# A change to a kernel

A Trainium2 kernel in raw Bass. Each change is traced through the code before it is run; then its result is given, and at the end why.

## The inputs

From the reference program:

~~~python
kernel_name = 'mk_xattn_ffn_d1_seqx_r8_465f9f'
~~~

The reference program's inputs, by name, type and shape:

~~~text
x: float32 [32, 64, 512]
ctx_4096: float32 [32, 64, 512]
L0_xattn_Wq: float32 [512, 4096]
L0_xattn_bq: float32 [4096]
L0_xattn_Wkv: float32 [512, 2048]
L0_xattn_bkv: float32 [2048]
L0_xattn_Wo: float32 [4096, 512]
L0_xattn_bo: float32 [512]
L0_ffn_router_w: float32 [8, 512]
L0_ffn_router_b: float32 [8]
L0_ffn_A: float32 [8, 16, 512]
L0_ffn_Bm: float32 [8, 512, 16]
~~~

## The kernel

This version passes the check below. Parts that the changes do not touch are left out, as marked.

~~~python
from contextlib import ExitStack
from itertools import count
import concourse.bass as bass
import concourse.mybir as mybir
F32 = mybir.dt.float32
F32R = mybir.dt.float32r
ACT = mybir.ActivationFunctionType
ALU = mybir.AluOpType
AX = mybir.AxisListType.X
P = 128
B, L, D = 32, 64, 512
NH, NKV, HD = 32, 8, 128
G = NH // NKV
KC = D // P
TOK = B * L
TILES = TOK // P
UTOK = 512
UNITS = TOK // UTOK
NU = NKV * UNITS
UB = UTOK // L
UT = UTOK // P
HP = G // 2
KVH = D // HD
CHUNKS = 2 * NKV // KVH // 2
PARTS = 2
PTILES = TILES // PARTS
STEPS = PARTS * CHUNKS
E, R = 8, 16
ER = E * R
FN = ER + E
ETILES = 8
EBATCHES = TILES // ETILES
ATT_SCALE = 1.0 / float(HD) ** 0.5
LN_EPS = 1e-5
LORA_SCALE = 8.0 / R
SKIP = -3.0e38
SLOTS = 3
LN_STEPS = 10
UNIT_TASKS = G + UT
def parse(line):
    return [(w.rstrip("0123456789"), int(w[1:])) if w[-1].isdigit() else (w,) for w in line.split()]
TENSOR_TAIL = parse(
    "A router f0 PV f1 Bm f2 W0 f3 D0 f4 D1 f5 D2 f6 D3 f7 D4 D5 D6 D7 W1 W2 W3 f8 f9 H0 D8 f10 D9 f11 e0 e1 D10 "
    "D11 e2 f12 e3 D12 f13 e4 D13 f14 e5 D14 f15 e6 D15 e7 H1 e8 e9 e10 e11 e12 e13 e14 e15")
VECTOR_TAIL = parse(
    "PV A router f0 n2 O f1 n3 Bm f2 n4 W0 f3 n5 f4 n6 f5 n7 f6 n8 f7 n9 R0 W1 G0 f8 n10 f9 n11 W2 H0 W3 f10 f11 "
    "e0 e1 S12 n12 n13 e2 f12 n14 e3 f13 n15 e4 f14 e5 f15 e6 e7 R1 G1 H1 e8 e9 e10 e11 e12 e13 e14 e15")
SCALAR_TAIL = parse("PV A router f0 O f1 Bm f2 f3 f4 f5 f6 f7 G0 f8 f9 H0 f10 f11 f12 f13 f14 f15 G1 H1")
def start_order():
    order = [("c", 0), ("c", 1), ("c", 2), ("c", 3)]
    for j in range(STEPS):
        part, chunk = j // CHUNKS, j % CHUNKS
        for t in range(PTILES):
            order.append(("V", j, t))
            if j == 0 and t == 0:
                order.append(("bias",))
            if chunk == 0 and t < 4:
                order.append(("c", part * PTILES + 4 + t))
            if t >= 4:
                order.append(("x", 4 * j + t - 4))
        for b in range(PTILES // 4):
            for k in range(KVH):
                order.append(("K", j, b, k))
                if b == 1 and chunk == CHUNKS - 1 and part + 1 < PARTS:
                    order.append(("c", (part + 1) * PTILES + k))
    return order
def start_vector_order(order):
    after = {}
    for j in range(STEPS):
        after["V", j, 1] = [("S", 4 * j)]
        first = ("c", j // CHUNKS * PTILES + 7) if j % CHUNKS == 0 else ("V", j, 3)
        after[first] = [("n", 4 * j), ("n", 4 * j + 1)]
        after["x", 4 * j] = [("n", 4 * j + 2)]
        after["x", 4 * j + 1] = [("n", 4 * j + 3)]
    steps = []
    for name in order:
        steps += [name] + after.get(name, [])
    return steps
def build(nc, x, ctx_in, wq, bq, wkv, bkv, wo, bo, router_w, router_b, A, Bm, out, keys_dram, values_dram):
    ctx = ExitStack()
    with ctx:
        def sb(name, shape, dt=F32):
            return ctx.enter_context(nc.sbuf_tensor(name, shape, dt))
        def sem(name):
            return ctx.enter_context(nc.semaphore(name))
# ... lines 86 to 95 left out
        rb_bc = sb("rb_bc", [P, E])
# ... lines 97 to 99 left out
        xT_h, xT_l = sb("xT_h", [P, KC, TOK], F32R), sb("xT_l", [P, KC, TOK], F32R)
# ... lines 101 to 105 left out
        oT_h, oT_l = sb("oT_h", [P, G, UTOK], F32R), sb("oT_l", [P, G, UTOK], F32R)
        cT = [tuple(q.rearrange("p b h l -> p (b h l)").rearrange("p (c n) -> p c n", c=KC) for q in (qT_h, qT_l)),
              (oT_h, oT_l)]
        (fw_h, bm_h), (fw_l, bm_l) = (
            (m[:, 0:KC * FN].rearrange("p (c n) -> p c n", c=KC), m[:, KC * FN:KC * FN + D])
            for m in (q.rearrange("p b h l -> p (b h l)") for q in (qT_h, qT_l)))
# ... lines 112 to 120 left out
        lg, lg2, sel1, sel2, mark = (
            s_mem[:, 2 * D + i * ETILES * E:2 * D + (i + 1) * ETILES * E].rearrange("p (t e) -> p t e", e=E)
            for i in range(5))
        m1, m2, top, diff, gate1, gate2 = (
            s_mem[:, 2 * D + 5 * ETILES * E + i * ETILES:2 * D + 5 * ETILES * E + (i + 1) * ETILES] for i in range(6))
        low_or_x = sb("low_or_x", [P, 2 * D])
        s_lo = low_or_x.rearrange("p (n l) -> p n l", l=L)
        xn = low_or_x.rearrange("p (t d) -> p t d", d=D)
        row_max = sb("row_max", [P, UB * HP])
        row_sum = sb("row_sum", [P, UB * HP])
        row_inv = sb("row_inv", [P, UB * HP])
        pT = sb("pT", [P, UB, HP, P], F32R)
        stats = sb("stats", [P, TILES, 6])
        mean, apart = sb("mean", [P, TILES]), sb("apart", [P, 4])
        rstd = sb("rstd", [P, TILES])
        exponent = sb("exponent", [P, 4])
        hwT_h, hwT_l = (o.rearrange("p h n -> p (h n)")[:, 0:ETILES * P] for o in (oT_h, oT_l))
        ring = ctx.enter_context(nc.psum_tensor("ring", [P, 2, 512], F32))
        att = ctx.enter_context(nc.psum_tensor("att", [P, 4, 512], F32))
        turn = ctx.enter_context(nc.psum_tensor("turn", [P, 2, 512], F32))
        att_s = att.rearrange("p n (b k l) -> p (n b) k l", k=2, l=L)
        att_o = att.rearrange("p n (b h l) -> p n b h l", b=2, h=G)
        att_f = att.rearrange("p n (t f) -> p (n t) f", t=2)
        bias_loaded, small_loaded, bc_loaded = sem("bias_loaded"), sem("small_loaded"), sem("bc_loaded")
        ident_cleared, ident_ready, const_ready = sem("ident_cleared"), sem("ident_ready"), sem("const_ready")
        w_loaded, wo_loaded, k_loaded, v_loaded = sem("w_loaded"), sem("wo_loaded"), sem("k_loaded"), sem("v_loaded")
        x_loaded = [sem(f"x_loaded{t}") for t in range(TILES)]
        c_loaded = [sem(f"c_loaded{t}") for t in range(PTILES)]
        kv_stored = [sem(f"kv_stored{t}") for t in range(SLOTS)]
        out_stored = sem("out_stored")
        ring_filled, tile_filled, scores_filled = sem("ring_filled"), sem("tile_filled"), sem("scores_filled")
        p_turned, o_filled = sem("p_turned"), sem("o_filled")
        experts_filled, hw_turned = sem("experts_filled"), sem("hw_turned")
        small_high, x_high, q_high, k_high = sem("small_high"), sem("x_high"), sem("q_high"), sem("k_high")
        s_lo_copied, exp_done = sem("s_lo_copied"), sem("exp_done")
        v_high, p_high, o_high = sem("v_high"), sem("p_high"), sem("o_high")
        w_high, wo_high = sem("w_high"), sem("wo_high")
        gate_exp, hw_high = sem("gate_exp"), sem("hw_high")
        ring_emptied, tile_emptied = sem("ring_emptied"), sem("tile_emptied")
        s_added, max_done = sem("s_added"), sem("max_done")
        sum_done, inv_done = sem("sum_done"), sem("inv_done")
        p_low, o_low, hw_low = sem("p_low"), sem("o_low"), sem("hw_low")
        ln_step, xn_ready, router_step, hw_ready = sem("ln_step"), sem("xn_ready"), sem("router_step"), sem("hw_ready")
# ... lines 164 to 166 left out
        START = start_order()
        ring_start = [name for name in START if name[0] not in ("c", "x")]
        ring_tail = [name for name in TENSOR_TAIL if name[0] in ("A", "router", "Bm", "W", "e")]
        pos = {name: n for n, name in enumerate(ring_start)}
        FIRST_UNIT = len(ring_start)
        TAIL_TASKS = FIRST_UNIT + G + UNIT_TASKS * (NU - 1)
        pos.update({name: TAIL_TASKS + n for n, name in enumerate(ring_tail)})
        def q_task(u, h):
            return FIRST_UNIT + h if isinstance(u, int) and u == 0 else FIRST_UNIT + G + UNIT_TASKS * (u - 1) + h
        def out_task(u, i):
            return FIRST_UNIT + G + UNIT_TASKS * (u - 1) + G + i
        def q_slot(u, h):
            return (FIRST_UNIT + h) % 2
        def out_slot(i):
            return out_task(1, i) % 2
        tile_no = {name: n for n, name in enumerate(name for name in START + TENSOR_TAIL if name[0] in "cxf")}
        norm_order = [name for name in START + TENSOR_TAIL if name[0] in "xf"]
        norm_no = {name: n for n, name in enumerate(norm_order)}
        batches = [("x", t) for t in range(0, TILES, 4)] + [("f", t) for t in range(0, TILES, 4)]
        kv_order = [name for name in START if name[0] in "KV"]
        kv_no = {name: m for m, name in enumerate(kv_order)}
        kv_value = []
        for m, name in enumerate(kv_order):
            kv_value.append((kv_value[m - SLOTS] if m >= SLOTS else 0) + (32 if name[0] == "V" else 16))
        def turned_tile(name):
            kind, t = name
            if kind != "c":
                return xT_h[:, :, t * P:(t + 1) * P], xT_l[:, :, t * P:(t + 1) * P]
            return tuple(part[:, :, (t % 4) * P:(t % 4 + 1) * P] for part in cT[t % PTILES // 4])
        block = ctx.enter_context(nc.Block())
        @block.sync
        def _(sp):
            def load_w(step, src, col):
                if not isinstance(step, int) or step > 0:
                    sp.wait_ge(wo_low, step * KC)
                sp.dma_start(raw[:], src[:, :, bass.ds(col, D)]).then_inc(w_loaded, 16)
            def load_wo(step, src):
                sp.wait_ge(w_low, step * KC + KC)
                sp.dma_start(raw[:], src).then_inc(wo_loaded, 16)
            def load_c(t):
                if t >= PTILES:
                    sp.wait_ge(tile_filled, tile_no["c", t - PTILES] + 1)
                sp.dma_start(c_stage[:, t % PTILES, :], c_rows[t * P:(t + 1) * P, :]).then_inc(c_loaded[t % PTILES], 16)
            def load_x(t):
                sp.dma_start(y[:, t, :], x_rows[t * P:(t + 1) * P, :]).then_inc(x_loaded[t], 16)
            def store_kv(name):
                m = kv_no[name]
                sp.wait_ge(ring_emptied, pos[name] + 1)
                part, chunk = name[1] // CHUNKS, name[1] % CHUNKS
                if name[0] == "V":
                    for i in range(2):
                        sp.dma_start(values_v[:, chunk * KVH:(chunk + 1) * KVH, 2 * (part * PTILES + name[2]) + i, :],
                                     kv_stage[i * L:(i + 1) * L, m % SLOTS, :].rearrange("p (g d) -> p g d", d=HD)
                                     ).then_inc(kv_stored[m % SLOTS], 16)
                else:
                    r0, c0 = (chunk * KVH + name[3]) * HD, (part * (PTILES // 4) + name[2]) * UTOK
                    sp.dma_start(keys_dram[r0:r0 + HD, c0:c0 + UTOK], kv_stage[:, m % SLOTS, :]).then_inc(kv_stored[m % SLOTS], 16)
            def values_weights(step):
                load_w(step, wkv_v, NKV * HD + step % CHUNKS * D)
# ... lines 226 to 234 left out
            for t in range(4):
                load_x(t)
            sp.dma_start(bo_bc, bo.rearrange("(a d) -> a d", a=1).broadcast_to([P, D])).then_inc(bc_loaded, 16)
            sp.dma_start(rb_bc[:], router_b.rearrange("(a d) -> a d", a=1).broadcast_to([P, E])).then_inc(bc_loaded, 16)
            for name in START:
                if name[0] in "KV":
                    if name[0] == "V" and name[2] == 0:
                        load_wo(name[1], wkv_v[:, :, name[1] % CHUNKS * D:(name[1] % CHUNKS + 1) * D])
                    if name == ("V", 0, 0):
                        sp.wait_ge(ring_filled, pos["bias",] + 1)
                        for t in range(4, TILES - PTILES):
                            load_x(t)
# ... lines 247 to 257 left out
                if name in (("K", 1, 1, 3), ("V", 2, 4)):
                    last = 11 if name[0] == "K" else 15
                    sp.wait_ge(tile_filled, tile_no["c", last] + 1)
                    for t in range(last - 3, last + 1):
                        load_x(t)
            def unit(g, T, first):
                step, u = STEPS + g, g * UNITS + T
                if first:
                    sp.wait_ge(resid_ready, TILES)
                    m = kv_no["K", 0, 0, 0]
                    sp.wait_ge(kv_stored[m % SLOTS], kv_value[m])
# ... lines 269 to 277 left out
                if T == 2 and isinstance(g, int) and g == NKV - 1:
# ... lines 279 to 281 left out
                    for c in range(KC):
                        sp.dma_start(bm_rows.rearrange("p (c e r) -> p c e r", c=KC, e=E)[:, c],
                                     Bm[:, c * P:(c + 1) * P, :].rearrange("e p r -> p e r")).then_inc(small_loaded, 16)
                elif T == 2:
                    load_w(step + 1, wq_v, (g + 1) * (G * HD))
                if first:
                    sp.wait_ge(ring_emptied, pos["V", STEPS - 1, PTILES - 1] + 1)
                    for m in range(SLOTS):
                        m += kv_no["V", 0, 3]
# ... lines 291 to 304 left out
            for t in range(TILES):
                sp.wait_ge(ring_emptied, pos["e", t] + 1)
                sp.dma_start(out_rows[t * P:(t + 1) * P, :], y[:, t, :]).then_inc(out_stored, 16)
            sp.wait_ge(out_stored, 16 * TILES)
        @block.gpsimd
        def _(pool):
# ... lines 311 to 318 left out
            pool.wait_ge(const_ready, 2)
            def low(dst, src, high_part):
                return nc.gpsimd.tensor_tensor(dst, src, high_part.bitcast(F32), ALU.subtract)
            def split_w(step, c):
                pool.wait_ge(w_high, step * KC + c + 1)
                low(w_l[:, c, :], raw[:, c, :], w_h[:, c, :]).then_inc(w_low, 1)
            def split_wo(step):
                for c in range(KC):
                    pool.wait_ge(wo_high, step * KC + c + 1)
                    low(wo_l[:, c, :], raw[:, c, :], wo_h[:, c, :]).then_inc(wo_low, 1)
            def shift(u, c):
                blocks = slice(c * UB, (c + 1) * UB)
                pool.wait_ge(max_done, u * 2 + c + 1)
                nc.gpsimd.tensor_tensor(s[:, blocks, :], s[:, blocks, :],
                                        row_max[:, blocks].unsqueeze(2).broadcast_to([P, UB, L]),
                                        ALU.subtract).then_inc(shifted, 1)
            def normalise(u, c):
                blocks = slice(c * UB, (c + 1) * UB)
                pool.wait_ge(inv_done, u * 2 + c + 1)
                nc.gpsimd.tensor_tensor(s[:, blocks, :], s[:, blocks, :],
                                        row_inv[:, blocks].unsqueeze(2).broadcast_to([P, UB, L]),
                                        ALU.mult).then_inc(probs_ready, 1)
            def root(kind, t0):
                pool.wait_ge(var_ready, batches.index((kind, t0)) + 1)
                nc.gpsimd.tensor_tensor(rstd[:, t0:t0 + 4], rstd[:, t0:t0 + 4], exponent[:],
                                        ALU.pow).then_inc(rstd_ready, 1)
            def unit(g, T, first):
# ... lines 346 to 349 left out
                pool.wait_ge(k_high, u + 1)
                low(kT[:, 1], k_raw[:], kT[:, 0]).then_inc(k_low, 1)
                pool.wait_ge(v_high, u + 1)
                low(v_l[:], v_raw[:], v_h[:]).then_inc(v_low, 1)
                if last_group and T >= 2:
                    root("f", 4 * (T - 2))
# ... lines 356 to 366 left out
            for j in range(STEPS):
# ... lines 368 to 371 left out
                for t in range(4 * j, 4 * j + 4):
                    pool.wait_ge(xn_ready, norm_no["x", t] + 1)
                    nc.gpsimd.tensor_tensor(y[:, t, :], y[:, t, :], bo_bc, ALU.add).then_inc(resid_ready, 1)
                for c in range(KC):
                    split_w(j + 1, c)
# ... lines 377 to 387 left out
        def _(act):
            def high(dst, src, bias_ap=None):
                if bias_ap is None:
                    return nc.scalar.activation(dst, src, ACT.Copy)
                return nc.scalar.activation(dst, src, ACT.Identity, bias=bias_ap)
            def split_w(step, c):
                if c == 0:
                    act.wait_ge(w_loaded, step * 16 + 16)
                high(w_h[:, c, :], raw[:, c, :]).then_inc(w_high, 1)
            def split_wo(step):
                act.wait_ge(wo_loaded, step * 16 + 16)
                for c in range(KC):
                    high(wo_h[:, c, :], raw[:, c, :]).then_inc(wo_high, 1)
            def tile_high(name):
                n = tile_no[name]
                act.wait_ge(tile_filled, n + 1)
                high(turned_tile(name)[0], turn[:, n % 2, :].rearrange("p (c n) -> p c n", c=KC)).then_inc(x_high, 1)
            def query_high(u, h):
                act.wait_ge(ring_filled, q_task(u, h) + 1)
                high(qT_h[:, :, h, :], ring[:, q_slot(u, h), :].rearrange("p (b l) -> p b l", l=L),
                     g_bias[:, h:h + 1]).then_inc(q_high, 1)
            def probs_high(u):
                for c in range(2):
                    act.wait_ge(p_turned, u * 2 - 1 + c)
                    t_c = turn[:, c, :].rearrange("p (b q) -> p b q", q=P)
                    high(pT[0:L, 4 * c:4 * c + 4, 0, :], t_c[0:L])
                    high(pT[L:P, 4 * c:4 * c + 4, 1, :], t_c[L:P]).then_inc(p_high, 1)
            def outputs_high(u):
                for j in range(4):
                    act.wait_ge(o_filled, u * 4 - 3 + j)
                    high(oT_h.rearrange("p h (n b l) -> p n b h l", b=2, l=L)[:, j], att_o[:, j]).then_inc(o_high, 1)
            def unit(g, T, first):
                step, u = STEPS + g, g * UNITS + T
# ... lines 421 to 424 left out
                if T == 0:
                    act.wait_ge(bias_ready, g + 1)
                query_high(u, 0)
                if T == 1:
                    if not second:
                        act.wait_ge(ring_filled, out_task(u - 1, UT - 1) + 1)
                    split_wo(step)
                if second:
# ... lines 433 to 436 left out
                if not second:
                    query_high(u, 1)
                act.wait_ge(k_loaded, u * 16 + 16)
                high(kT[:, 0], k_raw[:]).then_inc(k_high, 1)
                query_high(u, 2)
                act.wait_ge(v_loaded, u * 32 + 32)
                high(v_h[:], v_raw[:]).then_inc(v_high, 1)
                query_high(u, 3)
                for c in range(2):
                    act.wait_ge(scores_filled, u * 4 + 2 * c + 2)
                    blocks = slice(c * UB, (c + 1) * UB)
                    act.copy(s_lo[:, blocks, :], att_s[:, blocks, 1, :]).then_inc(s_lo_copied, 1)
                for c in range(2):
                    blocks = slice(c * UB, (c + 1) * UB)
                    act.wait_ge(shifted, u * 2 + c + 1)
                    nc.scalar.activation(s[:, blocks, :], s[:, blocks, :], ACT.Exp, scale=ATT_SCALE).then_inc(exp_done, 1)
                    if T == UNITS - 1 and not last_group:
                        split_w(step + 1, 2 * c)
                        split_w(step + 1, 2 * c + 1)
            for name in START:
# ... lines 457 to 462 left out
                elif name[0] == "V" and name[2] == 2:
                    if name[1] > 0:
                        act.wait_ge(ring_filled, pos["K", name[1] - 1, 1, KVH - 1] + 1)
                    split_wo(name[1])
                elif name[0] == "K" and name[2:] == (0, 0):
                    act.wait_ge(ring_filled, n)
                    for c in range(KC):
                        split_w(name[1] + 1, c)
# ... lines 471 to 478 left out
            for name in SCALAR_TAIL:
# ... lines 480 to 486 left out
                elif kind == "A":
                    act.wait_ge(ring_filled, n + 1)
                    high(fw_h[:, :, 0:ER], ring[:, n % 2, :].rearrange("p (c n) -> p c n", c=KC)).then_inc(small_high, 1)
                elif kind == "router":
                    act.wait_ge(ring_filled, n + 1)
                    high(fw_h[:, :, ER:FN], ring[:, n % 2, 0:KC * E].rearrange("p (c n) -> p c n", c=KC)).then_inc(small_high, 1)
                elif kind == "Bm":
                    act.wait_ge(ring_filled, n + 1)
                    high(bm_h, ring[:, n % 2, :]).then_inc(small_high, 1)
                elif kind == "G":
                    act.wait_ge(gate_diff, name[1] + 1)
                    nc.scalar.activation(diff, diff, ACT.Exp).then_inc(gate_exp, 1)
                else:
                    for c in range(2):
                        act.wait_ge(hw_turned, name[1] * 2 + c + 1)
                        if name[1] > 0:
                            act.wait_ge(ring_filled, pos["e", name[1] * ETILES - 1] + 1)
                        high(hwT_h[:, c * 512:(c + 1) * 512], turn[:, c, :]).then_inc(hw_high, 1)
        @block.vector
        def _(dve):
            def low(dst, src, high_part):
                return nc.vector.tensor_tensor(dst, src, high_part.bitcast(F32), ALU.subtract)
            def tile_low(name):
                hi, lo = turned_tile(name)
                n = tile_no[name]
                dve.wait_ge(x_high, n + 1)
                low(lo, turn[:, n % 2, :].rearrange("p (c n) -> p c n", c=KC), hi).then_inc(tile_emptied, 1)
            def keys_or_values(name):
                m, n = kv_no[name], pos[name]
                if m == 0:
                    dve.wait_ge(bias_loaded, 48)
                if m >= SLOTS:
                    dve.wait_ge(kv_stored[m % SLOTS], kv_value[m - SLOTS])
                dve.wait_ge(ring_filled, n + 1)
                chunk = name[1] % CHUNKS
                if name[0] == "V":
# ... lines 523 to 529 left out
            def ln_stats(kind, t0):
                for t in range(t0, t0 + 4):
                    tile_stats(kind, t)
                ln_combine(kind, t0)
            def tile_stats(kind, t):
                t0 = t // 4 * 4
                if kind == "f":
                    last = pos["W", 3] if t0 == TILES - 4 else out_task((NKV - 1) * UNITS + t0 // UT + 1, UT - 1)
                    dve.wait_ge(ring_emptied, last - 3 + t % 4 + 1)
                else:
                    dve.wait_ge(x_loaded[t], 16)
                nc.vector.bn_stats(stats[:, t, :], y[:, t, :]).then_inc(ln_step, 1)
            def ln_combine(kind, t0):
# ... lines 543 to 545 left out
                sq_e, sq_o = stats[:, four, 2], stats[:, four, 5]
                nc.vector.tensor_tensor(mean[:, four], mean_e, mean_o, ALU.add).then_inc(ln_step, 1)
                nc.vector.tensor_tensor(apart[:], mean_e, mean_o, ALU.subtract).then_inc(ln_step, 1)
                nc.vector.tensor_tensor(rstd[:, four], sq_e, sq_o, ALU.add).then_inc(ln_step, 1)
                dve.wait_ge(ln_step, done + 7)
                nc.vector.tensor_scalar(mean[:, four], mean[:, four], 0.5, None, ALU.mult).then_inc(ln_step, 1)
                nc.vector.tensor_tensor(apart[:], apart[:], apart[:], ALU.mult).then_inc(ln_step, 1)
                nc.vector.tensor_scalar(rstd[:, four], rstd[:, four], 1.0 / D, LN_EPS, ALU.mult,
                                        ALU.add).then_inc(ln_step, 1)
                dve.wait_ge(ln_step, done + 10)
                nc.vector.scalar_tensor_tensor(out=rstd[:, four], in0=apart[:], scalar=0.25, in1=rstd[:, four],
                                               op0=ALU.mult, op1=ALU.add).then_inc(var_ready, 1)
            def ln_tile(kind, t):
                n = norm_no[kind, t]
                if t % 4 == 0:
                    dve.wait_ge(rstd_ready, batches.index((kind, t)) + 1)
                if n >= 2:
                    dve.wait_ge(tile_filled, tile_no[norm_order[n - 2]] + 1)
                nc.vector.tensor_scalar(xn[:, n % 2, :], y[:, t, :], mean[:, t:t + 1], rstd[:, t:t + 1],
                                        ALU.subtract, ALU.mult).then_inc(xn_ready, 1)
            def s_max(u, c):
                blocks = slice(c * UB, (c + 1) * UB)
                dve.wait_ge(s_lo_copied, u * 2 + c + 1)
                nc.vector.tensor_tensor(s[:, blocks, :], att_s[:, blocks, 0, :], s_lo[:, blocks, :], ALU.add).then_inc(s_added, 1)
                dve.wait_ge(s_added, u * 2 + c + 1)
                nc.vector.tensor_reduce(row_max[:, blocks], s[:, blocks, :], AX, ALU.max).then_inc(max_done, 1)
            def s_sum(u, c):
                blocks = slice(c * UB, (c + 1) * UB)
                dve.wait_ge(exp_done, u * 2 + c + 1)
                nc.vector.tensor_reduce(row_sum[:, blocks], s[:, blocks, :], AX, ALU.add).then_inc(sum_done, 1)
                dve.wait_ge(sum_done, u * 2 + c + 1)
                nc.vector.reciprocal(row_inv[:, blocks], row_sum[:, blocks]).then_inc(inv_done, 1)
            def add_to_y(n, slot, t):
                dve.wait_ge(ring_filled, n + 1)
                nc.vector.tensor_tensor(y[:, t, :], ring[:, slot, :], y[:, t, :], ALU.add).then_inc(ring_emptied, 1)
            def query_low(u, h):
                dve.wait_ge(q_high, u * G + h + 1)
                nc.vector.scalar_tensor_tensor(
                    out=qT_l[:, :, h, :], in0=ring[:, q_slot(u, h), :].rearrange("p (b l) -> p b l", l=L),
                    scalar=g_bias[:, h:h + 1], in1=qT_h[:, :, h, :].bitcast(F32),
                    op0=ALU.add, op1=ALU.subtract).then_inc(ring_emptied, 1)
            def probs_low(u):
                for c in range(2):
                    dve.wait_ge(p_high, u * 2 - 1 + c)
                    t_c = turn[:, c, :].rearrange("p (b q) -> p b q", q=P)
                    b_c = slice(4 * c, 4 * c + 4)
                    low(pT[L:P, b_c, 0, :], t_c[0:L], pT[0:L, b_c, 0, :])
                    low(pT[0:L, b_c, 1, :], t_c[L:P], pT[L:P, b_c, 1, :]).then_inc(p_low, 1)
            def outputs_low(u):
                for j in range(4):
                    dve.wait_ge(o_high, u * 4 - 3 + j)
                    oh, ol = (o.rearrange("p h (n b l) -> p n b h l", b=2, l=L)[:, j] for o in (oT_h, oT_l))
                    low(ol, att_o[:, j], oh).then_inc(o_low, 1)
            def unit(g, T, first):
                u, T_prev = g * UNITS + T, (T + UNITS - 1) % UNITS
                def add_out(i):
                    if not first:
                        add_to_y(out_task(u, i), out_slot(i), T_prev * UT + i)
# ... lines 604 to 610 left out
                if second:
                    dve.wait_ge(resid_ready, TILES)
                    probs_low(u)
                    query_low(u, 1)
# ... lines 615 to 640 left out
                if last:
                    tile_stats("f", TILES - 5)
                    ln_combine("f", TILES - 8)
            steps = count(1)
            def chain(ins):
                ins.then_inc(router_step, 1)
                dve.wait_ge(router_step, next(steps))
            def over(v):
                return v.unsqueeze(2).broadcast_to([P, ETILES, E])
            def first_max(values, peak, sel):
                chain(nc.vector.tensor_reduce(peak, values, AX, ALU.max))
                chain(nc.vector.tensor_tensor(mark, values, over(peak), ALU.is_ge))
                chain(nc.vector.tensor_tensor(mark, mark, rev[:].unsqueeze(1).broadcast_to([P, ETILES, E]), ALU.mult))
                chain(nc.vector.tensor_reduce(top, mark, AX, ALU.max))
                chain(nc.vector.tensor_tensor(sel, mark, over(top), ALU.is_equal))
            def router_choice(batch):
                dve.wait_ge(experts_filled, (batch + 1) * ETILES)
                chain(nc.vector.tensor_tensor(lg, att_f[:, :, ER:FN], rb_bc[:].unsqueeze(1).broadcast_to([P, ETILES, E]), ALU.add))
                first_max(lg, m1, sel1)
                chain(nc.vector.scalar_tensor_tensor(out=lg2, in0=sel1, scalar=SKIP, in1=lg, op0=ALU.mult, op1=ALU.add))
                first_max(lg2, m2, sel2)
                nc.vector.tensor_tensor(diff, m2, m1, ALU.subtract).then_inc(gate_diff, 1)
            def router_gates(batch):
                dve.wait_ge(gate_exp, batch + 1)
                chain(nc.vector.tensor_scalar(top, diff, 1.0, 1.0 / LORA_SCALE, ALU.add, ALU.mult))
                chain(nc.vector.reciprocal(gate1, top))
                chain(nc.vector.tensor_tensor(gate2, gate1, diff, ALU.mult))
                chain(nc.vector.tensor_tensor(sel1, sel1, over(gate1), ALU.mult))
                chain(nc.vector.tensor_tensor(sel2, sel2, over(gate2), ALU.mult))
                chain(nc.vector.tensor_tensor(sel1, sel1, sel2, ALU.add))
                for c in range(2):
                    if batch > 0:
                        dve.wait_ge(hw_turned, 2 * batch)
                    ts = slice(4 * c, 4 * c + 4)
                    nc.vector.tensor_tensor(hw[:, ts, :].rearrange("p t (e r) -> p t e r", e=E),
                                            att_f[:, ts, 0:ER].rearrange("p t (e r) -> p t e r", e=E),
                                            sel1[:, ts, :].unsqueeze(3).broadcast_to([P, 4, E, R]),
                                            ALU.mult).then_inc(hw_ready, 1)
            def hw_lows(batch):
                for c in range(2):
                    dve.wait_ge(hw_high, batch * 2 + c + 1)
                    low(hwT_l[:, c * 512:(c + 1) * 512], turn[:, c, :], hwT_h[:, c * 512:(c + 1) * 512]).then_inc(hw_low, 1)
            dve.wait_ge(const_ready, 2)
            for name in start_vector_order(START):
                kind, n = name[0], pos.get(name)
                if kind == "bias":
                    dve.wait_ge(ring_filled, n + 1)
                    nc.vector.tensor_copy(bias[:], ring[:, n % 2, 0:NH + NKV]).then_inc(ring_emptied, 1)
                    dve.wait_ge(ring_emptied, n + 1)
                elif kind in "KV":
                    keys_or_values(name)
                elif kind == "S":
                    ln_stats("x", name[1])
                elif kind == "n":
                    ln_tile("x", name[1])
                else:
                    tile_low(name)
            dve.wait_ge(bc_loaded, 32)
# ... lines 699 to 706 left out
            for name in VECTOR_TAIL:
# ... lines 708 to 718 left out
                elif kind == "A":
                    dve.wait_ge(small_high, 1)
                    low(fw_l[:, :, 0:ER], ring[:, n % 2, :].rearrange("p (c n) -> p c n", c=KC), fw_h[:, :, 0:ER]).then_inc(ring_emptied, 1)
                elif kind == "router":
                    dve.wait_ge(small_high, 2)
                    low(fw_l[:, :, ER:FN], ring[:, n % 2, 0:KC * E].rearrange("p (c n) -> p c n", c=KC), fw_h[:, :, ER:FN]).then_inc(ring_emptied, 1)
                elif kind == "Bm":
                    dve.wait_ge(small_high, 3)
                    low(bm_l, ring[:, n % 2, :], bm_h).then_inc(ring_emptied, 1)
                elif kind == "PV":
                    probs_low(NU)
# ... lines 730 to 738 left out
        def _(pe):
            mm = nc.tensor.matmul
            def passes(dst, stat, mov, start, stop):
                mm(dst, stat[0], mov[0], start=start, stop=False)
                mm(dst, stat[0], mov[1], start=False, stop=False)
                return mm(dst, stat[1], mov[0], start=False, stop=stop)
            def wait_slot(n):
                if not isinstance(n, int) or n >= 2:
                    pe.wait_ge(ring_emptied, n - 1)
            def turn_columns(dst, src, width=P):
                rows = src.shape[0]
                for c in range(KC):
                    last = nc.tensor.transpose(dst[:, c * width:(c + 1) * width], src[:, c * P:(c + 1) * P],
                                               ident[0:rows, 0:rows])
                return last
            def turn_tile(name):
                (kind, t), n = name, tile_no[name]
                if kind == "c":
                    pe.wait_ge(c_loaded[t % PTILES], 16 * (t // PTILES + 1))
                    src = c_stage[:, t % PTILES, :]
                else:
                    pe.wait_ge(xn_ready, norm_no[name] + 1)
                    src = xn[:, norm_no[name] % 2, :]
                if n >= 2:
                    pe.wait_ge(tile_emptied, n - 1)
                if kind == "f" and t < 2:
                    pe.wait_ge(p_low, NU * 2)
                if kind == "f" and t in (10, 11):
                    pe.wait_ge(hw_low, t - 10 + 1)
                turn_columns(turn[:, n % 2, :], src).then_inc(tile_filled, 1)
            def values(name):
                _, step, t = name
                n = pos[name]
                tile = ("c", step // CHUNKS * PTILES + t)
                pe.wait_ge(tile_emptied, tile_no[tile] + 1)
                wait_slot(n)
                tokens_h, tokens_l = turned_tile(tile)
                for c in range(KC):
                    if t == 0:
                        pe.wait_ge(w_low, step * KC + c + 1)
                    last = passes(ring[:, n % 2, :], (tokens_h[:, c], tokens_l[:, c]), (w_h[:, c, :], w_l[:, c, :]),
                                  c == 0, c == KC - 1)
                last.then_inc(ring_filled, 1)
            def keys(name):
                _, step, b, k = name
                n, cols = pos[name], slice(k * HD, (k + 1) * HD)
                wait_slot(n)
                for c in range(KC):
                    if b == 0 and k == 0:
                        pe.wait_ge(wo_low, step * KC + c + 1)
                    last = passes(ring[:, n % 2, :], (wo_h[:, c, cols], wo_l[:, c, cols]),
                                  (cT[b][0][:, c, :], cT[b][1][:, c, :]), c == 0, c == KC - 1)
                last.then_inc(ring_filled, 1)
            def queries(g, T, u, h):
                tok, cols = slice(T * UTOK, (T + 1) * UTOK), slice(h * HD, (h + 1) * HD)
                wait_slot(q_task(u, h))
                for c in range(KC):
                    if T == 0 and h == 0:
                        pe.wait_ge(w_low, (STEPS + g) * KC + c + 1)
                    last = passes(ring[:, q_slot(u, h), :], (w_h[:, c, cols], w_l[:, c, cols]),
                                  (xT_h[:, c, tok], xT_l[:, c, tok]), c == 0, c == KC - 1)
                last.then_inc(ring_filled, 1)
            def out_project(u, n, slot, i):
                pe.wait_ge(o_low, u * 4 - 3 + i)
                wait_slot(n)
                tok = slice(i * P, (i + 1) * P)
                for h in range(G):
                    last = passes(ring[:, slot, :], (oT_h[:, h, tok], oT_l[:, h, tok]),
                                  (wo_h[:, h, :], wo_l[:, h, :]), h == 0, h == G - 1)
                last.then_inc(ring_filled, 1)
            def scores(u, first):
                pe.wait_ge(ring_emptied, q_task(u, G - 1) + 1)
# ... lines 811 to 821 left out
            def turn_probs(u, first):
                for c in range(2):
                    pe.wait_ge(probs_ready, u * 2 + c + 1)
                    if not first:
                        pe.wait_ge(p_low, u * 2)
                    for b in range(4 * c, 4 * c + 4):
                        last = nc.tensor.transpose(turn[:, c, (b % 4) * P:(b % 4 + 1) * P],
                                                   s[:, HP * b:HP * b + HP, :].rearrange("p k l -> p (k l)"), ident[:])
                    last.then_inc(p_turned, 1)
            def outputs(u):
                pe.wait_ge(v_low, u)
                for b in range(UB):
                    if b % 4 == 0:
                        pe.wait_ge(p_low, u * 2 - 1 + b // 4)
                    dst = att[:, b // 2, (b % 2) * 256:(b % 2 + 1) * 256]
                    probs = pT[:, b, :, :].rearrange("p k l -> p (k l)")
                    mm(dst, v_h[:, b, :], probs, start=True, stop=False)
                    last = mm(dst, v_l[:, b, :], probs, start=False, stop=True)
                    if b % 2:
                        last.then_inc(o_filled, 1)
# ... lines 842 to 850 left out
                if not second:
                    queries(g, T, u, 1)
                for h in range(2, G):
                    queries(g, T, u, h)
                if T == 1:
                    pe.wait_ge(wo_low, (STEPS + g) * KC + KC)
                if not first:
                    out_project(u, out_task(u, 0), out_slot(0), 0)
                scores(u, first)
                if not first:
                    for i in range(1, UT):
                        out_project(u, out_task(u, i), out_slot(i), i)
                if not first:
                    turn_probs(u, first)
            def down(t):
                batch, i = t // ETILES, t % ETILES
                if batch == 0:
                    pe.wait_ge(o_low, NU * 4)
                else:
                    pe.wait_ge(hw_ready, 2 * batch)
                pe.wait_ge(ring_emptied, pos["Bm",] + 1)
                pe.wait_ge(tile_emptied, tile_no["f", t] + 1)
                sl = slice(t * P, (t + 1) * P)
                for c in range(KC):
                    last = passes(att_f[:, i, 0:FN], (xT_h[:, c, sl], xT_l[:, c, sl]),
                                  (fw_h[:, c, :], fw_l[:, c, :]), c == 0, c == KC - 1)
                last.then_inc(experts_filled, 1)
            def turn_products(batch):
                for c in range(2):
                    pe.wait_ge(hw_ready, batch * 2 + c + 1)
                    pe.wait_ge(tile_emptied, tile_no["f", 9 if batch == 0 else TILES - 1] + 1)
                    for t in range(4 * c, 4 * c + 4):
                        last = nc.tensor.transpose(turn[:, c, (t % 4) * P:(t % 4 + 1) * P], hw[:, t, :], ident[:])
                    last.then_inc(hw_turned, 1)
            def up(t):
                n, batch, i = pos["e", t], t // ETILES, t % ETILES
                pe.wait_ge(hw_low, batch * 2 + i // 4 + 1)
                wait_slot(n)
                sl = slice(i * P, (i + 1) * P)
                passes(ring[:, n % 2, :], (hwT_h[:, sl], hwT_l[:, sl]), (bm_h, bm_l),
                       True, True).then_inc(ring_filled, 1)
            pe.wait_ge(ident_ready, 1)
            for name in START:
                kind, n = name[0], pos.get(name)
                if kind == "bias":
                    rows = NH + NKV
                    wait_slot(n)
                    pe.wait_ge(bias_loaded, 48)
                    nc.tensor.transpose(ring[:, n % 2, 0:rows], bias_rows, ident[0:rows, 0:rows]).then_inc(ring_filled, 1)
                elif kind == "V":
                    values(name)
                elif kind == "K":
                    keys(name)
                else:
                    turn_tile(name)
            pe.wait_ge(tile_emptied, tile_no["x", TILES - 1] + 1)
            unit(0, 0, True)
            for T in range(1, UNITS):
# ... lines 909 to 914 left out
            for name in TENSOR_TAIL:
# ... lines 916 to 920 left out
                elif kind == "A":
                    pe.wait_ge(small_loaded, 16 * (2 + KC))
                    wait_slot(n)
                    turn_columns(ring[:, n % 2, :], a_rows).then_inc(ring_filled, 1)
                elif kind == "router":
                    wait_slot(n)
                    turn_columns(ring[:, n % 2, :], router_rows, E).then_inc(ring_filled, 1)
                elif kind == "Bm":
                    wait_slot(n)
                    turn_columns(ring[:, n % 2, :], bm_rows).then_inc(ring_filled, 1)
                elif kind == "f":
                    turn_tile(name)
# ... lines 933 to 938 left out
_INS = ["x", "ctx_4096", "L0_xattn_Wq", "L0_xattn_bq", "L0_xattn_Wkv", "L0_xattn_bkv", "L0_xattn_Wo", "L0_xattn_bo",
        "L0_ffn_router_w", "L0_ffn_router_b", "L0_ffn_A", "L0_ffn_Bm"]
def kernel(**inputs):
# ... lines 942 to 947 left out
    for name in _INS:
        a = _np.ascontiguousarray(inputs[name])
        arrays[f"in_{name}_dram"] = a
        args.append(nc.dram_tensor(f"in_{name}_dram", a.shape, _mybir.dt.from_np(a.dtype), kind="ExternalInput").ap())
    args.append(nc.dram_tensor("out_dram", (B, L, D), F32, kind="ExternalOutput").ap())
    args.append(nc.dram_tensor("keys_dram", (NKV * HD, TOK), F32, kind="Internal").ap())
    args.append(nc.dram_tensor("values_dram", (NKV * L, B * HD), F32, kind="Internal").ap())
# ... lines 955 to 958 left out
~~~

## The check

Each version is built for the chip and then run in the instruction-level simulator with its race detector on. The run must end, and the outputs must be finite and agree with the reference within bounds. A version can fail by a data race, a semaphore race, a deadlock, NaN or inf, wrong values, a read of memory that it has not written, or a refusal by the build. The simulator fills memory that was never written with NaN and refuses most reads of bytes that still belong to an earlier tile.

## Change 1, to the kernel above

~~~diff
--- before.py
+++ after.py
@@ -40,12 +40,12 @@
 def parse(line):
     return [(w.rstrip("0123456789"), int(w[1:])) if w[-1].isdigit() else (w,) for w in line.split()]
 TENSOR_TAIL = parse(
-    "A router f0 PV f1 Bm f2 W0 f3 D0 f4 D1 f5 D2 f6 D3 f7 D4 D5 D6 D7 W1 W2 W3 f8 f9 H0 D8 f10 D9 f11 e0 e1 D10 "
-    "D11 e2 f12 e3 D12 f13 e4 D13 f14 e5 D14 f15 e6 D15 e7 H1 e8 e9 e10 e11 e12 e13 e14 e15")
+    "A router f0 PV f1 Bm f2 W0 f3 W1 f4 D0 f5 W2 D1 f6 D2 W3 f7 D3 f8 D4 f9 D5 f10 D6 f11 f12 f13 D7 D8 D9 D10 "
+    "D11 H0 D12 D13 f14 f15 e0 D14 e1 D15 e2 e3 e4 e5 H1 e6 e7 e8 e9 e10 e11 e12 e13 e14 e15")
 VECTOR_TAIL = parse(
-    "PV A router f0 n2 O f1 n3 Bm f2 n4 W0 f3 n5 f4 n6 f5 n7 f6 n8 f7 n9 R0 W1 G0 f8 n10 f9 n11 W2 H0 W3 f10 f11 "
-    "e0 e1 S12 n12 n13 e2 f12 n14 e3 f13 n15 e4 f14 e5 f15 e6 e7 R1 G1 H1 e8 e9 e10 e11 e12 e13 e14 e15")
-SCALAR_TAIL = parse("PV A router f0 O f1 Bm f2 f3 f4 f5 f6 f7 G0 f8 f9 H0 f10 f11 f12 f13 f14 f15 G1 H1")
+    "PV A router f0 n2 O f1 n3 Bm f2 n4 W0 f3 n5 W1 f4 n6 f5 n7 W2 f6 n8 W3 f7 n9 f8 n10 S12 f9 n11 f10 n12 f11 "
+    "n13 f12 n14 f13 n15 R0 G0 H0 f14 f15 e0 e1 R1 e2 e3 G1 e4 e5 H1 e6 e7 e8 e9 e10 e11 e12 e13 e14 e15")
+SCALAR_TAIL = parse("PV A router f0 O f1 Bm f2 f3 f4 f5 f6 f7 f8 f9 f10 f11 f12 f13 G0 H0 f14 f15 G1 H1")
 def start_order():
     order = [("c", 0), ("c", 1), ("c", 2), ("c", 3)]
     for j in range(STEPS):
@@ -134,13 +134,13 @@
         mean, apart = sb("mean", [P, TILES]), sb("apart", [P, 4])
         rstd = sb("rstd", [P, TILES])
         exponent = sb("exponent", [P, 4])
-        hwT_h, hwT_l = (o.rearrange("p h n -> p (h n)")[:, 0:ETILES * P] for o in (oT_h, oT_l))
+        hwT_h, hwT_l = (o.rearrange("p h n -> p (h n)").rearrange("p (k n) -> p k n", k=EBATCHES) for o in (oT_h, oT_l))
         ring = ctx.enter_context(nc.psum_tensor("ring", [P, 2, 512], F32))
         att = ctx.enter_context(nc.psum_tensor("att", [P, 4, 512], F32))
         turn = ctx.enter_context(nc.psum_tensor("turn", [P, 2, 512], F32))
         att_s = att.rearrange("p n (b k l) -> p (n b) k l", k=2, l=L)
         att_o = att.rearrange("p n (b h l) -> p n b h l", b=2, h=G)
-        att_f = att.rearrange("p n (t f) -> p (n t) f", t=2)
+        att_f = att[:, :, 0:3 * FN].rearrange("p n (k f) -> p n k f", f=FN)
         bias_loaded, small_loaded, bc_loaded = sem("bias_loaded"), sem("small_loaded"), sem("bc_loaded")
         ident_cleared, ident_ready, const_ready = sem("ident_cleared"), sem("ident_ready"), sem("const_ready")
         w_loaded, wo_loaded, k_loaded, v_loaded = sem("w_loaded"), sem("wo_loaded"), sem("k_loaded"), sem("v_loaded")
@@ -193,6 +193,11 @@
             if kind != "c":
                 return xT_h[:, :, t * P:(t + 1) * P], xT_l[:, :, t * P:(t + 1) * P]
             return tuple(part[:, :, (t % 4) * P:(t % 4 + 1) * P] for part in cT[t % PTILES // 4])
+        def expert_place(t):
+            if t < ETILES:
+                return t // 2, t % 2, t
+            bank, third = (t - ETILES) % 4, 2 - (t - ETILES) // 4
+            return bank, third, 2 * bank + third - 1
         block = ctx.enter_context(nc.Block())
         @block.sync
         def _(sp):
@@ -499,9 +504,7 @@
                 else:
                     for c in range(2):
                         act.wait_ge(hw_turned, name[1] * 2 + c + 1)
-                        if name[1] > 0:
-                            act.wait_ge(ring_filled, pos["e", name[1] * ETILES - 1] + 1)
-                        high(hwT_h[:, c * 512:(c + 1) * 512], turn[:, c, :]).then_inc(hw_high, 1)
+                        high(hwT_h[:, name[1], c * 512:(c + 1) * 512], turn[:, c, :]).then_inc(hw_high, 1)
         @block.vector
         def _(dve):
             def low(dst, src, high_part):
@@ -655,7 +658,10 @@
                 chain(nc.vector.tensor_tensor(sel, mark, over(top), ALU.is_equal))
             def router_choice(batch):
                 dve.wait_ge(experts_filled, (batch + 1) * ETILES)
-                chain(nc.vector.tensor_tensor(lg, att_f[:, :, ER:FN], rb_bc[:].unsqueeze(1).broadcast_to([P, ETILES, E]), ALU.add))
+                for i in range(2):
+                    last = nc.vector.tensor_tensor(lg.rearrange("p (n k) e -> p n k e", k=2)[:, :, i], att_f[:, :, batch + i, ER:FN],
+                                                   rb_bc[:].unsqueeze(1).broadcast_to([P, 4, E]), ALU.add)
+                chain(last)
                 first_max(lg, m1, sel1)
                 chain(nc.vector.scalar_tensor_tensor(out=lg2, in0=sel1, scalar=SKIP, in1=lg, op0=ALU.mult, op1=ALU.add))
                 first_max(lg2, m2, sel2)
@@ -668,18 +674,18 @@
                 chain(nc.vector.tensor_tensor(sel1, sel1, over(gate1), ALU.mult))
                 chain(nc.vector.tensor_tensor(sel2, sel2, over(gate2), ALU.mult))
                 chain(nc.vector.tensor_tensor(sel1, sel1, sel2, ALU.add))
-                for c in range(2):
-                    if batch > 0:
-                        dve.wait_ge(hw_turned, 2 * batch)
-                    ts = slice(4 * c, 4 * c + 4)
+                if batch > 0:
+                    dve.wait_ge(hw_turned, 2 * batch)
+                for bank in range(4):
+                    ts = slice(2 * bank, 2 * bank + 2)
                     nc.vector.tensor_tensor(hw[:, ts, :].rearrange("p t (e r) -> p t e r", e=E),
-                                            att_f[:, ts, 0:ER].rearrange("p t (e r) -> p t e r", e=E),
-                                            sel1[:, ts, :].unsqueeze(3).broadcast_to([P, 4, E, R]),
+                                            att_f[:, bank, batch:batch + 2, 0:ER].rearrange("p t (e r) -> p t e r", e=E),
+                                            sel1[:, ts, :].unsqueeze(3).broadcast_to([P, 2, E, R]),
                                             ALU.mult).then_inc(hw_ready, 1)
             def hw_lows(batch):
                 for c in range(2):
                     dve.wait_ge(hw_high, batch * 2 + c + 1)
-                    low(hwT_l[:, c * 512:(c + 1) * 512], turn[:, c, :], hwT_h[:, c * 512:(c + 1) * 512]).then_inc(hw_low, 1)
+                    low(hwT_l[:, batch, c * 512:(c + 1) * 512], turn[:, c, :], hwT_h[:, batch, c * 512:(c + 1) * 512]).then_inc(hw_low, 1)
             dve.wait_ge(const_ready, 2)
             for name in start_vector_order(START):
                 kind, n = name[0], pos.get(name)
@@ -763,8 +769,8 @@
                     pe.wait_ge(tile_emptied, n - 1)
                 if kind == "f" and t < 2:
                     pe.wait_ge(p_low, NU * 2)
-                if kind == "f" and t in (10, 11):
-                    pe.wait_ge(hw_low, t - 10 + 1)
+                if kind == "f" and t >= TILES - 2:
+                    pe.wait_ge(hw_low, t - (TILES - 2) + 1)
                 turn_columns(turn[:, n % 2, :], src).then_inc(tile_filled, 1)
             def values(name):
                 _, step, t = name
@@ -863,31 +869,31 @@
                 if not first:
                     turn_probs(u, first)
             def down(t):
-                batch, i = t // ETILES, t % ETILES
-                if batch == 0:
+                bank, third, _ = expert_place(t)
+                if t < ETILES + 4:
                     pe.wait_ge(o_low, NU * 4)
                 else:
-                    pe.wait_ge(hw_ready, 2 * batch)
+                    pe.wait_ge(hw_ready, bank + 1)
                 pe.wait_ge(ring_emptied, pos["Bm",] + 1)
                 pe.wait_ge(tile_emptied, tile_no["f", t] + 1)
                 sl = slice(t * P, (t + 1) * P)
                 for c in range(KC):
-                    last = passes(att_f[:, i, 0:FN], (xT_h[:, c, sl], xT_l[:, c, sl]),
+                    last = passes(att_f[:, bank, third, :], (xT_h[:, c, sl], xT_l[:, c, sl]),
                                   (fw_h[:, c, :], fw_l[:, c, :]), c == 0, c == KC - 1)
                 last.then_inc(experts_filled, 1)
             def turn_products(batch):
                 for c in range(2):
-                    pe.wait_ge(hw_ready, batch * 2 + c + 1)
-                    pe.wait_ge(tile_emptied, tile_no["f", 9 if batch == 0 else TILES - 1] + 1)
+                    pe.wait_ge(hw_ready, batch * 4 + 2 * c + 2)
+                    pe.wait_ge(tile_emptied, tile_no["f", TILES - 3 if batch == 0 else TILES - 1] + 1)
                     for t in range(4 * c, 4 * c + 4):
                         last = nc.tensor.transpose(turn[:, c, (t % 4) * P:(t % 4 + 1) * P], hw[:, t, :], ident[:])
                     last.then_inc(hw_turned, 1)
             def up(t):
-                n, batch, i = pos["e", t], t // ETILES, t % ETILES
+                n, batch, i = pos["e", t], t // ETILES, expert_place(t)[2]
                 pe.wait_ge(hw_low, batch * 2 + i // 4 + 1)
                 wait_slot(n)
                 sl = slice(i * P, (i + 1) * P)
-                passes(ring[:, n % 2, :], (hwT_h[:, sl], hwT_l[:, sl]), (bm_h, bm_l),
+                passes(ring[:, n % 2, :], (hwT_h[:, batch, sl], hwT_l[:, batch, sl]), (bm_h, bm_l),
                        True, True).then_inc(ring_filled, 1)
             pe.wait_ge(ident_ready, 1)
             for name in START:
~~~

### Trace

1. Hunks in diff order.
 - Tail strings: new orders for tensor, vector and scalar queues.
 - `hwT_h/hwT_l`: two 1024-column planes of `oT_h/oT_l`, indexed by batch.
 - `att_f`: four banks, three places of FN = 136 columns each.
 - `expert_place(t)`: returns bank, third and index.
 - Scalar H: the `ring_filled` wait goes; the write goes to plane `name[1]`.
 - `router_choice`: two adds, only the second chained.
 - `router_gates`: four products, one `hw_ready` per bank.
 - `hw_lows`: plane index.
 - `turn_tile`: the `hw_low` wait moves to f14 and f15.
 - `down`, `turn_products`, `up`: new places and counts.

2. Geometry. 3*136 = 408 columns is 1632 bytes, inside the 2048-byte bank, so no matmul output crosses a bank. D0..D7 go to bank t//2, third t%2, index t. D8..D11 go to banks 0..3, third 2, indices 1,3,5,7. D12..D15 go to banks 0..3, third 1, indices 0,2,4,6. For batch 1 the reader takes `att_f[:, :, batch + i, ER:FN]`, thirds 1 and 2, into `lg` index 2*bank+i, which agrees. `up` uses index `expert_place(t)[2]`, so e8 reads columns 128..255 of plane 1 and waits for `hw_low` 3; e15 takes index 6 and waits for 4. Values match.

3. Do the new tails keep the ring order? `ring_tail` is still A router Bm W0 W1 W2 W3 e0..e15, so `pos` values are unchanged, and `last - 3 + t % 4 + 1` in `tile_stats` still finds W0..W3 consecutive. The vector tail empties in the same order. Closed.

4. Do the queues lock? Tensor f3 W1 f4 D0 f5 W2 against vector f3 n5 W1 f4 n6 f5 n7 W2: W1 needs Bm emptied, done after f1; W2 needs W0 emptied, done before f3. W3 needs W1 emptied, before f4. f12 needs n12, which the vector does after f10; n12 needs S12's `rstd_ready`, and S12 needs W3 emptied, which precedes f7 in the vector tail. The gpsimd line that runs `root("f", 12)` is left out. n14 needs `tile_filled` of f12 and n15 that of f13; both precede D7 on the tensor queue.

5. Later part. Vector R0 needs `experts_filled` 8, set by D7. G0 needs the scalar's exponent, which stands after f13 in its tail. H0 on the tensor queue needs `hw_ready` 2 and 4, and f13 emptied. f14 needs `hw_low` 1, f15 needs 2. Vector e0 e1 R1: D14 and D15 stand by e0 and e1 in the tensor tail, so 16 is reached. G1 follows e3 on the vector queue; tensor e4 and e5 need e2 and e3 emptied, then H1 needs `hw_ready` 6 and 8. e6 follows H1, and vector H1 precedes e6. No cycle appears.

6. Turn banks. f tiles have n = 32 + t, slot t%2. H0 writes both slots after f13 is emptied (so f12 too), f14 returns to slot 0 after the first `hw_low`, f15 to slot 1 after the second. H1 waits for f15. Closed.

7. `hwT` planes lie in `oT`, which W0..W3 read. The scalar writes plane 0 after `hw_turned`, posted by transposes issued after W3. The Trainium skill's TensorE page says matmuls start and complete in program order, so those reads are over. Plane 1 is separate from plane 0, so the dropped `ring_filled` wait, which guarded e0..e7 reading plane 0, has nothing left to guard. `hw` itself is rewritten only after `hw_turned` 2. Closed.

8. The unchained first add in `router_choice`: does the maximum read a stale `lg`? The second add stands between, and `chain(last)` waits for that add. VectorE's queue is strict FIFO, and the vector page reports that one intervening DVE op removes the stale read. Operands are [P,4,8] on each side, one PSUM input and one SBUF input. Closed.

9. The `down` waits. Passing code: batch 1 waited for `hw_ready` 2*batch, so every vector read of `att` for batch 0 was over before the tensor engine wrote there again. New code: `if t < ETILES + 4: pe.wait_ge(o_low, NU * 4)`, so D8..D11 wait only for the attention outputs, Bm emptied and their own tiles f8..f11. Tensor tail: `f12 f13 D7 D8 D9 D10 D11 H0`. Are the bytes disjoint from what R0 reads? Yes: D8..D11 write third 2, columns 272..407; R0 and the products of batch 0 read thirds 0 and 1. Data is not overwritten, and the `first_mm` of D8 clears bits, not data, with no group of the bank still open.

10. Are the banks disjoint too? No. D7 posts `experts_filled` 8, and the vector, after n15, is released to run `att_f[:, :, 0, ER:FN]`, reading banks 0, 1, 2 and 3 across all 128 partitions. The tensor queue goes straight on to D8, twelve matmuls into bank 0 on 128 partitions, then D9 in bank 1, D10 in bank 2, D11 in bank 3. D8's waits are already met: f8 was emptied before n15, Bm long before. No semaphore orders D8..D11 against R0's two adds, nor against the products of `router_gates(0)`. The PSUM page says that TensorE writing and VectorE reading one bank and quadrant at once raises an error, with disjoint columns too, and that ordering must go by bank, not by address. This is a PSUM bank conflict.

11. Remaining places. D12..D15 wait for `hw_ready` bank+1, after the product that last reads that bank, and stand behind H0, which needs 4. R1 waits for 16 experts, so no tensor write to `att` is left then. Only D8..D11 against batch 0's reads stands open.

12. Weighing. Geometry, indices, counts, turn slots and queue orders hold, so neither wrong values nor a hang is expected. The unordered pair is tensor D8..D11 against the vector's R0 reads in the same four banks, released by the same D7 and so close in time on practically any schedule. The remaining doubt is whether the detector judges by bank or only by bytes, since the bytes are disjoint. The forecast is a data race through a bank conflict, met first at R0.

Verdict before the run: it fails with a data race (chance of passing: 21 in 100).

### Result

The version failed with a data race.

~~~text
PsumBankConflict: PSUM bank conflict (core 0): DVE READ(att) and the earlier PE WRITE(att) both use PSUM bank 2, partitions 0-31, and nothing orders them: the earlier instruction is PE instruction #5937 and engine DVE is only synchronized with PE instructions through #5925.
Prior Instruction I-6614 :  PE Matmult out=[dt.float32@att_set+272:[[2048, 128], [1, 136]]] in=[dt.float32r@qT_h_set+408:[[2048, 128], [1, 136]], dt.float32r@xT_l_set+7168:[[8192, 128], [1, 128]]] start_tensor_calc=False stop_tensor_calc=True tile_size=(128, 128) tile_position=(0, 0)  update:S[experts_filled]++1
Current Instruction I-2888 : DVE TensorTensor wait:S[experts_filled]>=8 out=[dt.float32@s_mem_set+1024:[[1536, 128], [16, 4], [1, 8]]] in=[dt.float32@att_set+128:[[2048, 128], [512, 4], [1, 8]], dt.float32@rb_bc_set:[[8, 128], [0, 4], [1, 8]]] op=AluOpType.add 
~~~

## Trying a fix

Step 10 found this. DVE's TensorTensor at att+128 waiting for experts_filled 8 is R0's first add; PE #5937, writing att+272, is D8's last matmul, twelve past #5925. Putting R0 behind D11, by waiting for 12, orders both adds and batch 0's products, leaving D8..D11 ahead of H0.

~~~diff
--- before.py
+++ after.py
@@ -658,5 +658,5 @@
                 chain(nc.vector.tensor_tensor(sel, mark, over(top), ALU.is_equal))
             def router_choice(batch):
-                dve.wait_ge(experts_filled, (batch + 1) * ETILES)
+                dve.wait_ge(experts_filled, ETILES + 4 * (batch + 1))
                 for i in range(2):
                     last = nc.vector.tensor_tensor(lg.rearrange("p (n k) e -> p n k e", k=2)[:, :, i], att_f[:, :, batch + i, ER:FN],
~~~

R0 now waits for 12 and R1 still for 16. D8..D11 need only tiles that the vector queue empties before R0, so no cycle arises. D12..D15 stand behind H0, which needs all four products of batch 0, so no matmul meets those reads. The remaining risk is a fault hidden behind the first one, in the new tails or left-out lines; the printed counts and turn slots hold, so passing is likely. Chance of passing: 88 in 100.

The patched version passed the check.

The run confirms that waiting for 12, then 16, passes the check; it was not run on a chip. The patch cures the fault. It gives up the overlap of D8..D11 with R0 and batch 0's products. The forecast's "need only tiles" is false: D8..D11 also wait for `o_low` at `NU * 4` and Bm's `ring_emptied`, both met before R0. No other printed place needs mending.

## Why change 1 failed

The deciding rule is the one that the Trainium skill's PSUM page gives: order by bank × quadrant, not by address.

Before the change, `pe.wait_ge(hw_ready, 2 * batch)` in `down` held batch 1 behind the products of batch 0, the vector's last reads of `att` for that batch.

On a chip (not run) the PSUM page measures this pairing raising `PSUM_COLLISION` with wrong reads, even at disjoint columns, when the accesses overlap.

The trace in hindsight. The forecast was right, and for the reported cause. Steps 9 and 10 decided it, and both hold. The recount confirms 408 columns and 1632 bytes, indices 1,3,5,7 and 0,2,4,6, `hw_ready` 2, 4, 6, 8, and the slots of f12..f15.

The result settles step 12's doubt: for two engines in one PSUM bank, the detector judges by bank and quadrant, not by bytes. Step 4 rested in part on a left-out gpsimd line, `root("f", 12)`. The failing run stopped at the conflict; the patched version ran to the end with the new tails, places and turn slots in it, so steps 2 to 8 are borne out together, apart from R0's count, which the patch raised from 8 to 12, though no run tested them singly.

To carry over. When two engines access one PSUM bank, check that their accesses are ordered per bank and quadrant, even where the columns are disjoint. A wait that is relaxed for "free" columns loses that order unless another wait keeps it.
